# A change to a kernel

A Trainium2 kernel in raw Bass. Each change is traced through the code before it is run; then its result is given, and at the end why.

## The inputs

From the reference program:

~~~python
kernel_name = 'mk_prb_d1_jaxref_r8_e9d5bd'
_drawn_inputs = setup_inputs
def setup_inputs(seed: int=0):
    np.random.seed(seed)
    _w = jnp.asarray
    def _L0_attn_setup():
        import jax, jax.numpy as jnp
        import numpy as np
        EMB, KDIM, B, S = (128, 64, 8, 256)
        key = jax.random.key(seed)
        kx, kq, kk, kv1, kv2 = jax.random.split(key, 5)
        def xavier(k, shape):
            fan_in, fan_out = shape
            lim = (6.0 / (fan_in + fan_out)) ** 0.5
            return jax.random.uniform(k, shape, jnp.float32, -lim, lim)
        return {'x': jax.random.normal(kx, (B, S, EMB), jnp.float32), 'w_q': xavier(kq, (EMB, KDIM)), 'w_k': xavier(kk, (EMB, KDIM)), 'w_v1': xavier(kv1, (EMB, KDIM)), 'w_v2': xavier(kv2, (KDIM, EMB))}
    _L0_attn_in = _L0_attn_setup()
    def _L0_ffn_setup():
        import jax, jax.numpy as jnp
        import numpy as np
        E = 16
        H = 128
        F = 256
        TOP_K = 1
        B, S = (2, 128)
        key = jax.random.key(seed)
        ks = jax.random.split(key, 7)
        s = 0.02
        return {'hidden_states': jax.random.normal(ks[0], (B, S, H), jnp.float32), 'w_router': jax.random.normal(ks[1], (E, H), jnp.float32) * s, 'gate_up_proj': jax.random.normal(ks[2], (E, H, 2 * F), jnp.float32) * s, 'down_proj': jax.random.normal(ks[3], (E, F, H), jnp.float32) * s, 'w_gate': jax.random.normal(ks[4], (F, H), jnp.float32) * s, 'w_up': jax.random.normal(ks[5], (F, H), jnp.float32) * s, 'w_down': jax.random.normal(ks[6], (H, F), jnp.float32) * s}
    _L0_ffn_in = _L0_ffn_setup()
    _d = {'L0_attn_x': _L0_attn_in['x'], 'L0_attn_w_q': _L0_attn_in['w_q'], 'L0_attn_w_k': _L0_attn_in['w_k'], 'L0_attn_w_v1': _L0_attn_in['w_v1'], 'L0_attn_w_v2': _L0_attn_in['w_v2'], 'L0_ffn_w_router': _L0_ffn_in['w_router'], 'L0_ffn_gate_up_proj': _L0_ffn_in['gate_up_proj'], 'L0_ffn_down_proj': _L0_ffn_in['down_proj'], 'L0_ffn_w_gate': _L0_ffn_in['w_gate'], 'L0_ffn_w_up': _L0_ffn_in['w_up'], 'L0_ffn_w_down': _L0_ffn_in['w_down']}
    _x0 = _d['L0_attn_x']
    _d['L0_attn_x'] = jax.random.normal(jax.random.fold_in(jax.random.key(seed), 1), (4, 1024, 128), dtype=_x0.dtype)
    del _x0
    return _d
def setup_inputs(seed=0):
    import zlib
    import numpy as np
    out = dict(_drawn_inputs(seed))
    spreads = {}
    factors = {'L0_ffn_w_router': 8.0,
     'L0_ffn_gate_up_proj': 8.0,
     'L0_ffn_down_proj': 8.0,
     'L0_ffn_w_gate': 6.961,
     'L0_ffn_w_up': 6.905,
     'L0_ffn_w_down': 6.879}
    for name, (base, spread) in spreads.items():
        noise = np.random.default_rng([zlib.crc32(name.encode()), seed]).standard_normal(out[name].shape)
        drawn = base * np.exp(spread * noise) if base else spread * noise
        out[name] = jnp.asarray(drawn.astype(out[name].dtype))
    for name, factor in factors.items():
        out[name] = (out[name] * factor).astype(out[name].dtype)
    return out
~~~

## The kernel

This version passes the check below. Parts that the changes do not touch are left out, as marked.

~~~python
from contextlib import ExitStack
import numpy as np
import concourse.bass as bass
import concourse.mybir as mybir
from concourse.alu_op_type import AluOpType as ALU
ACT = mybir.ActivationFunctionType
AX = mybir.AxisListType
F32 = mybir.dt.float32
F32R = mybir.dt.float32r
BF16 = mybir.dt.bfloat16
I32 = mybir.dt.int32
U32 = mybir.dt.uint32
U16 = mybir.dt.uint16
P = 128
GT = 4
GC = GT * P
EPS = 1e-5
MASKED = -3.0e38
NO_TOKEN = 1 << 20
def build(nc, x, w_small, w_gate_up, w_down, scratch, y_rows, out):
    B, S, EMB = x.shape
    NT = B * S // P
    NG = NT // GT
    BT = S // P
    BG = BT // GT
    NE, FE = w_down.shape[1], w_down.shape[2]
    KD = 64
    FC = FE // P
    NS = scratch.shape[0] // P
    NP = NS // 2
    ID, SCORE, ROW = P, P + 1, P + 2
    VR = KD + NE
    EB = NE // B
# ... lines 34 to 40 left out
    WS = DOWN0 + FC * P
    assert w_small.shape[1] == WS
    STEPS = GT + 2 * GT
    with ExitStack() as ctx:
        top = [(nc.sbuf_base + 31) // 32 * 32]
        def size(shape, dt):
            n = 2 if dt in (BF16, U16) else 4
            for d in shape[1:]:
                n *= d
            return (n + 31) // 32 * 32
        def sb(name, shape, dt=F32):
            t = nc.alloc_sbuf_tensor_at(name, shape, dt, offset=top[0])
            top[0] += size(shape, dt)
            return t
        def overlay(start, parts):
            got = []
            for name, shape, dt in parts:
                got.append(nc.alloc_sbuf_tensor_at(name, shape, dt, offset=start))
                start += size(shape, dt)
            return got, start
# ... lines 61 to 63 left out
        rows = sb("rows", [P, NT, ROW])
        rows_end = top[0]
        qk_all = sb("qk_all", [P, NT * P])
        vr_all = sb("vr_all", [P, NT, VR])
        weh = sb("weh", [P, NE, 2 * FE], F32R)
        we_raw = nc.alloc_sbuf_tensor_at("we_raw", [P, NE, 2 * FE], F32, offset=top[0])
        wel = sb("wel", [P, NE, 2 * FE], F32R)
        wed = sb("wed", [P, NE, FE])
        identf = sb("identf", [P, P])
        wv2 = sb("wv2", [P, P])
        identb = sb("identb", [P, P], BF16)
        causal = sb("causal", [P, P], BF16)
        before = sb("before", [P, P], BF16)
# ... lines 77 to 86 left out
        total, diff, sq, m2, both, var = [sb(f"ln{i}", [P, BT]) for i in range(6)]
# ... lines 88 to 106 left out
        att_start = top[0]
# ... lines 108 to 118 left out
        hot_size = 2 * size([P, BT, NE], F32) + size([P, BT], F32)
        hot_eq, hot_sel, hot_first = a[2 * XB + 2 * FC:]
        c, c_end = overlay(att_start, [(f"prob{i}", [P, (i + 1) * P], F32) for i in PROB_ORDER]
                           + [(f"pt{n}", [P, GC], F32) for n in range(PTS)]
                           + [(f"mixed{g}", [P, GC], F32) for g in range(BG)])
        prob, pt, mixed = [c[PROB_ORDER.index(i)] for i in range(BT)], c[BT:BT + PTS], c[BT + PTS:]
        (rt_over,), b_end = overlay(c_end, [("rt_over", [1, NS, NE], F32)])
        d, d_end = overlay(rows_start, [(f"xeh{q}", [P, 2, P], F32R) for q in range(2)]
                           + [(f"xel{q}", [P, 2, P], F32R) for q in range(2)]
                           + [(f"esg{q}", [P, 2, FE], F32) for q in range(2)]
                           + [(f"eh{q}", [P, 2, FE], F32) for q in range(2)]
                           + [(f"eht{q}", [P, 2, FC, P], F32) for q in range(2)])
        xeh, xel, esg, eh, eht = [d[2 * n:2 * n + 2] for n in range(5)]
# ... lines 132 to 134 left out
        assert max(a_end, b_end, y_end, last_end) <= nc.sbuf_usable_end, (a_end, b_end, y_end, nc.sbuf_usable_end)
        def psum(name, cols):
            return ctx.enter_context(nc.psum_tensor(name, [P, cols], F32))
        big = [psum(f"big{n}", 2 * GC) for n in range(2)]
        mid = [psum(f"mid{n}", GC) for n in range(2)]
        acc = [psum(f"acc{n}", GC) for n in range(2)]
        right = big[1][:, GC:2 * GC]
        def sem(name, n=None):
            if n is None:
                return ctx.enter_context(nc.semaphore(name))
            return [ctx.enter_context(nc.semaphore(f"{name}{i}")) for i in range(n)]
        x_group_loaded = sem("x_group_loaded", 2)
        x_loaded, we_loaded, wed_loaded = sem("x_loaded", B), sem("we_loaded", B), sem("wed_loaded")
        ws_loaded = sem("ws_loaded")
        blanked, scratch_blank = sem("blanked"), sem("scratch_blank")
        const_made, const_step = sem("const_made"), sem("const_step")
        ws_split, ws_hi = sem("ws_split"), sem("ws_hi")
        wv2_loaded = sem("wv2_loaded")
        mixed_kept, mixed_out = sem("mixed_kept", 2), sem("mixed_out", 2)
        last_kept, last_out, left_done = sem("last_kept"), sem("last_out"), sem("left_done")
        ln_step, var_ready, rstd_ready = sem("ln_step"), sem("var_ready"), sem("rstd_ready")
        xn_ready, xt_done = sem("xn_ready", 2), sem("xt_done", 2)
        xt_kept = sem("xt_kept", 2)
        xth_ready, xtl_ready = sem("xth_ready", 2), sem("xtl_ready", 2)
        vr_done, vr_kept = sem("vr_done", 2), sem("vr_kept", 2)
        qk_done, qk_kept = sem("qk_done", 2), sem("qk_kept", 2)
# ... lines 161 to 172 left out
        pt_done, pt_ready, pv_done = sem("pt_done"), sem("pt_ready"), sem("pv_done")
        rden_ready, att_added, out_written = sem("rden_ready"), sem("att_added", 2), sem("out_written")
# ... lines 175 to 180 left out
        y_back, y_summed, last_summed = sem("y_back", 2 * B), sem("y_summed"), sem("last_summed")
# ... lines 182 to 187 left out
        def score_block(i):
            at = (i % 2) * GC if i < GT else 0
            return big[i // 2 if i < GT else i % 2], at
        def weighed(b, g, r):
            if b == B - 1 and g == 1:
                return acc[1][:, 0:P] if r == GT - 1 else big[r // 2][:, r % 2 * GC:r % 2 * GC + P]
            return acc[g][:, r * P:(r + 1) * P]
        def xt_bank(g):
            return g if g < 2 else 0 if g == 2 else 1
        def flat(ap):
            return ap.rearrange("p a b -> p (a b)")
        def spread(ap, n):
            return ap[:, :, None].to_broadcast([ap.shape[0], ap.shape[1], n])
        def repeat(ap, n):
            return ap[:, None, :].to_broadcast([ap.shape[0], n, ap.shape[1]])
        def live(p):
            return 0 <= p < NP
        SENT = [sum(used_tiles for used_tiles in ([2] * (NP - 1) + [1])[r::NY]) for r in range(NY)]
        def rows_at(p):
            return big[0] if isinstance(p, int) and p == 0 else mid[0]
        def used(p):
            return 1 if isinstance(p, int) and p == NP - 1 else 2
        @block.sync
        def _(sp):
            def load_x(b):
                sp.dma_start(res[:, b * BT:(b + 1) * BT, :], x_tiles[:, b * BT:(b + 1) * BT, :]
                             ).then_inc(x_loaded[b], 16)
            def load_x_group(u):
                t = slice(u * GT, (u + 1) * GT)
                sp.dma_start(res[:, t, :], x_tiles[:, t, :]).then_inc(x_group_loaded[u], 16)
# ... lines 218 to 220 left out
            def load_weights(b):
                e = slice(b * EB, (b + 1) * EB)
                sp.dma_start(we_raw[:, e, :], w_gate_up[:, e, :]).then_inc(we_loaded[b], 16)
# ... lines 224 to 232 left out
            def load_raw(b):
                col = b * S
                for half in range(2):
                    at_half = slice(half * KD, (half + 1) * KD)
                    sp.dma_start(q_raw[at_half, :], qk_all[0:KD, bass.ds(col, S)]).then_inc(raw_ready, 16)
                    sp.dma_start(k_raw[b % 2][at_half, :], qk_all[KD:P, bass.ds(col, S)]
                                 ).then_inc(raw_ready, 16)
            def store(t):
                sp.dma_start(out_tiles[:, bass.ds(t, GT), :], res[:, bass.ds(t, GT), :]).then_inc(out_written, 16)
# ... lines 242 to 256 left out
            def load_rows(first_slot, q):
                sp.dma_start(xe[q][:, :, :],
                             scratch[bass.ds(first_slot, 2 * P), :].rearrange("(v p) r -> p v r", p=P)
                             ).then_inc(xe_loaded[q], 16)
            def load_info(n):
                first = n * INFO * P
                sp.dma_start(slot_info[:, n * INFO:(n + 1) * INFO, :],
                             scratch[first:first + INFO * P, ID:ROW].rearrange("(t p) r -> p t r", p=P)
                             ).then_inc(info_loaded[n], 16)
# ... lines 266 to 284 left out
            sp.wait_ge(ey_done, NP)
            for g in READ_ORDER:
                t = slice(g * GT, (g + 1) * GT)
                sp.dma_start(expert_out[:, t, :], y_groups[g]).then_inc(y_back[g], 16)
            for g in range(ON_POOL):
                sp.wait_ge(y_summed, g + 1)
                store(g * GT)
            for g in DVE_ORDER[BG:]:
                sp.wait_ge(last_summed, DVE_ORDER.index(g) + 1)
                store(g * GT)
            sp.wait_ge(att_added[0], FIRST + B)
            store((B - 1) * BT)
            for t0, t1 in LAST_STORES:
                sp.wait_ge(last_added, t1)
                t = slice(NT - GT + t0, NT - GT + t1)
                sp.dma_start(out_tiles[:, t, :], res[:, t, :]).then_inc(out_written, 16)
            sp.wait_ge(out_written, 16 * (B * BG - 1 + len(LAST_STORES)))
            sp.wait_ge(scratch_blank, 16)
        @block.gpsimd
        def _(pool):
# ... lines 305 to 311 left out
            def rsqrt(b, u):
                half = slice(u * GT, (u + 1) * GT)
                t = slice(b % 2 * BT + u * GT, b % 2 * BT + (u + 1) * GT)
                pool.wait_ge(var_ready, b + 2 if b else u + 1)
                pool.tensor_tensor(rstd[:, t], var[:, half], minus_half[:, half], ALU.pow).then_inc(rstd_ready, 1)
            pool.memset(identb[:, :], 0.0).then_inc(const_step, 1)
            pool.memset(causal[:, :], 0.0).then_inc(const_step, 1)
# ... lines 319 to 348 left out
            def weights_lo(t):
                pool.wait_ge(weh_ready, ((t + 1) * LOW_PIECE - 1) // (2 * FE) + 1)
                cols = slice(t * LOW_PIECE, (t + 1) * LOW_PIECE)
                experts = slice(ON_DVE, NE)
                pool.tensor_tensor(flat(wel[:, experts, :])[:, cols], flat(we_raw[:, experts, :])[:, cols],
                                   flat(weh[:, experts, :])[:, cols].bitcast(F32), ALU.subtract
                                   ).then_inc(wel_ready, 1)
# ... lines 356 to 372 left out
            for t in range(NT):
# ... lines 374 to 377 left out
                weights_lo(t)
            def last_keys_hi(first, stop):
                pool.tensor_copy(k_hi[:, first:stop], k_raw[0][:, first:stop]).then_inc(k_hi_pieces, 1)
            def last_keys_lo(first, stop, n):
                pool.wait_ge(k_hi_pieces, n)
                last = pool.tensor_tensor(k_lo[:, first:stop], k_raw[0][:, first:stop],
                                          k_hi[:, first:stop].bitcast(F32), ALU.subtract)
                if first < S // 2 <= stop or stop == S:
                    last.then_inc(k_lo_ready, 1)
            def k_column(n):
                return K_FIRST + n * K_PIECE
# ... lines 389 to 392 left out
            for p in range(NP):
# ... lines 394 to 396 left out
                for t in range(2 * p, 2 * p + used(p)):
                    pool.indirect_dma_start(y_rows, bass.IndirectOffsetOnAxis(ap=slot_info[:, t, 0:1].bitcast(U32), axis=0),
                                            y[p % NY][:, t % 2, :], None, bounds_check=NT * P - 1,
                                            oob_is_err=False).then_inc(y_sent[p % NY], 16)
                    if k_column(t) < S:
                        last_keys_hi(k_column(t), k_column(t + 1))
                    if t and k_column(t - 1) < S:
                        last_keys_lo(k_column(t - 1), k_column(t), t + 1)
            for g in range(ON_POOL):
                t = slice(g * GT, (g + 1) * GT)
                pool.wait_ge(att_added[g % BG], FIRST + g // BG + 1)
                pool.wait_ge(y_back[g], 16)
                pool.tensor_tensor(flat(res[:, t, :]), flat(res[:, t, :]), flat(expert_out[:, t, :]), ALU.add
                                   ).then_inc(y_summed, 1)
        @block.vector
        def _(dve):
            mean_e, m2_e, mean_o, m2_o = (stats[:, :, i] for i in (1, 2, 4, 5))
            def ln_tiles(b, u):
                if u is None:
                    return slice(0, BT), b * (BT + 6) + 6
                return slice(u * GT, (u + 1) * GT), u * (GT + 6)
            def statistics(b, tiles):
                if not (isinstance(b, int) and b == 0):
                    dve.wait_ge(rstd_ready, 2 * b)
                for t in tiles:
                    dve.bn_stats(stats[:, t, :], flat(res[:, bass.ds(b * BT + t, 1), :])
                                 ).then_inc(ln_step, 1)
            def statistics_2(b, u=None):
                t, n0 = ln_tiles(b, u)
                dve.wait_ge(ln_step, n0 + (BT if u is None else GT))
                dve.tensor_tensor(total[:, t], mean_e[:, t], mean_o[:, t], ALU.add).then_inc(ln_step, 1)
                dve.tensor_tensor(diff[:, t], mean_e[:, t], mean_o[:, t], ALU.subtract).then_inc(ln_step, 1)
                dve.tensor_tensor(m2[:, t], m2_e[:, t], m2_o[:, t], ALU.add).then_inc(ln_step, 1)
            def statistics_3(b, u=None):
                t, n0 = ln_tiles(b, u)
                dve.wait_ge(ln_step, n0 + (BT if u is None else GT) + 3)
                if u is None:
                    for n in range(2):
# ... lines 435 to 438 left out
            def statistics_4(b, u=None):
                t, n0 = ln_tiles(b, u)
                dve.wait_ge(ln_step, n0 + (BT if u is None else GT) + 5)
                dve.scalar_tensor_tensor(out=both[:, t], in0=sq[:, t], scalar=P / 4, in1=m2[:, t], op0=ALU.mult,
                                         op1=ALU.add).then_inc(ln_step, 1)
            def statistics_5(b, u=None):
                t, n0 = ln_tiles(b, u)
                dve.wait_ge(ln_step, n0 + (BT if u is None else GT) + 6)
                dve.tensor_scalar(var[:, t], both[:, t], 1.0 / P, EPS, ALU.mult, ALU.add).then_inc(var_ready, 1)
# ... lines 448 to 456 left out
            def xt_lo(g):
                b, u = g // 2, g % 2
                dve.wait_ge(xth_ready[u], b + 1)
                dve.tensor_tensor(xtl[g % XB][:, :], qk_all[:, g * GC:(g + 1) * GC], xth[g % XB][:, :].bitcast(F32), ALU.subtract
                                  ).then_inc(xtl_ready[u], 1)
            def hidden(g, c):
                dve.wait_ge(sg_ready[c], g + 1)
                if g < NG - 1:
                    dve.wait_ge(ffn_done, FIRST + g)
                dve.tensor_tensor((h if g < NG - 1 else h_last)[c][:, :], sg[c][:, :], big[c][:, GC:2 * GC], ALU.mult).then_inc(h_ready[c], 1)
            def add_shared(g):
                b, u = g // 2, g % 2
                dve.wait_ge(ffn_done, FIRST + g + 1)
                r = flat(res[:, bass.ds(g * GT, GT), :])
                dve.tensor_tensor(r, acc[u][:, :], r, ALU.add).then_inc(shared_added[u], 1)
            def top_logit(g):
                b, u = g // 2, g % 2
                dve.wait_ge(vr_kept[u], FIRST + b + 1)
                dve.tensor_reduce(highest[:, bass.ds(g * GT, GT)], vr_all[:, bass.ds(g * GT, GT), KD:VR], AX.X,
                                  ALU.max).then_inc(top_ready, 1)
            def to_score():
                dve.wait_ge(tanh_ready, 1)
                dve.tensor_scalar(rows[:, :, SCORE], score[:, :], 0.5, 0.5, ALU.mult, ALU.add).then_inc(score_ready, 1)
# ... lines 480 to 496 left out
            def group_statistics(u):
                dve.wait_ge(x_group_loaded[u], 16)
                statistics(0, range(u * GT, (u + 1) * GT))
                for part in (statistics_2, statistics_3, statistics_4, statistics_5):
                    part(0, u)
            def batch_statistics(b):
                dve.wait_ge(x_loaded[b], 16)
                statistics(b, range(BT))
                for part in (statistics_2, statistics_3, statistics_4, statistics_5):
                    part(b)
# ... lines 507 to 547 left out
            def weights_lo(e):
                dve.wait_ge(weh_ready, NE - ON_DVE + e + 1)
                dve.tensor_tensor(flat(wel[:, e:e + 1, :]), flat(we_raw[:, e:e + 1, :]),
                                  flat(weh[:, e:e + 1, :]).bitcast(F32), ALU.subtract).then_inc(wel_ready, 1)
            def split_q_lo(b, half):
                cols = slice(half * S // 2, (half + 1) * S // 2)
                dve.wait_ge(q_hi_ready, 2 * b + half + 1)
                dve.scalar_tensor_tensor(out=q_hl[KD:P, cols], in0=q_raw[KD:P, cols], scalar=float(KD) ** -0.5,
                                         in1=q_hl[KD:P, cols].bitcast(F32), op0=ALU.mult, op1=ALU.subtract
                                         ).then_inc(q_lo_ready, 1)
            def split_k_hi(b, half):
                cols = slice(half * S // 2, (half + 1) * S // 2)
                dve.wait_ge(raw_ready, 64 * b + 64)
                dve.wait_ge(s_done, FIRST + b * BT)
                dve.tensor_copy(k_hi[:, cols], k_raw[b % 2][:, cols]).then_inc(k_hi_ready, 1)
            def split_k_lo(b, half):
                cols = slice(half * S // 2, (half + 1) * S // 2)
                dve.wait_ge(k_hi_ready, 2 * (b if b < B - 2 else b - 1) + half + 1)
                dve.tensor_tensor(k_lo[:, cols], k_raw[b % 2][:, cols], k_hi[:, cols].bitcast(F32), ALU.subtract
                                  ).then_inc(k_lo_ready, 1)
            def split_k(b, half):
                split_k_hi(b, half)
                split_k_lo(b, half)
            def sum_tiles(part):
                dve.wait_ge(onehot_ready, B)
                e = slice(part * NE // 2, (part + 1) * NE // 2)
                dve.tensor_tensor_scan(flat(upto_tile[:, e, :]), flat(same_expert[:, e, :]), flat(onehot[:, e, :]),
                                       0.0, ALU.mult, ALU.add).then_inc(tiles_summed, 1)
# ... lines 576 to 586 left out
            def place_tokens():
                dve.wait_ge(ranked, 1)
                dve.tensor_reduce(rt_slots[:, :], mid[0][:, :].rearrange("p (e t) -> p t e", t=NT), AX.X,
                                  ALU.max).then_inc(ranks_used, 1)
                dve.wait_ge(ranks_used, 1)
                dve.tensor_scalar(slot[:, :], rt_slots[:, :], -CHOSEN, None, ALU.add).then_inc(slots_ready, 1)
# ... lines 593 to 642 left out
            weights_lo(2)
            def row_max(b, *tiles):
                for i in tiles:
                    highest_score(b, i)
            def highest_score(b, i):
                dve.wait_ge(s_done, FIRST + b * BT + i + 1)
                buf, at = score_block(i)
                dve.tensor_reduce(negmax[:, i:i + 1], buf[:, at:at + (i + 1) * P], AX.X, ALU.max,
                                  negate=True).then_inc(max_ready, 1)
            def sums(b):
                dve.wait_ge(exp_done, FIRST + b * BT + BT)
                for g in range(BG):
                    dve.wait_ge(att_added[g], FIRST + b)
                dve.reciprocal(rden[:, :], den[:, :]).then_inc(rden_ready, 1)
            def add_returned(g):
                tiles = slice(g * GT, (g + 1) * GT)
                if g < BG * (B - 1):
                    dve.wait_ge(att_added[g % BG], FIRST + g // BG + 1)
                dve.wait_ge(y_back[g], 16)
                dve.tensor_tensor(flat(res[:, tiles, :]), flat(res[:, tiles, :]), flat(expert_out[:, tiles, :]),
                                  ALU.add).then_inc(last_summed, 1)
            def keep_mixed(b, g):
                dve.wait_ge(pv_done, FIRST + b * STEPS + (STEPS if g else GT))
                dve.tensor_copy(mixed[g][:, :], acc[g][:, :]).then_inc(mixed_kept[g], 1)
            def add_attention(b, g):
                if b == B - 1:
                    dve.wait_ge(last_summed, DVE_ORDER.index(b * BG + g) + 1)
                dve.wait_ge(rden_ready, FIRST + b + 1)
                dve.wait_ge(mixed_out[g], b + 1)
                for t in range(GT):
                    r = flat(res[:, b * BT + g * GT + t:b * BT + g * GT + t + 1, :])
                    last = dve.scalar_tensor_tensor(
                        out=r, in0=weighed(b, g, t), scalar=rden[:, g * GT + t:g * GT + t + 1],
                        in1=r, op0=ALU.mult, op1=ALU.add)
                last.then_inc(att_added[g], 1)
            def add_last(t):
                if t == 0:
                    dve.wait_ge(last_summed, DVE_ORDER.index(B * BG - 1) + 1)
                    dve.wait_ge(rden_ready, FIRST + B)
                dve.wait_ge(last_out, t + 1)
                r = flat(res[:, NT - GT + t:NT - GT + t + 1, :])
                dve.scalar_tensor_tensor(out=r, in0=weighed(B - 1, 1, t), scalar=rden[:, GT + t:GT + t + 1],
                                         in1=r, op0=ALU.mult, op1=ALU.add).then_inc(last_added, 1)
            def rows_lo(p, q):
                dve.wait_ge(xeh_ready, p + 1)
                n = used(p)
                dve.tensor_tensor(flat(xel[q][:, 0:n, :]), rows_at(p)[:, 0:n * P],
                                  flat(xeh[q][:, 0:n, :]).bitcast(F32), ALU.subtract).then_inc(xel_ready, 1)
            hidden(NG - 1, 0)
            weights_lo(3)
# ... lines 693 to 726 left out
            def keep_hidden(p, q):
                dve.wait_ge(eht_done, p + 1)
                dve.wait_ge(ey_done, max(p - 1, 0))
                n = used(p)
                dve.tensor_copy(eht[q][:, 0:n, :, :].rearrange("p v c t -> p (v c t)"),
                                mid[1][:, 0:n * FC * P]).then_inc(eht_ready, 1)
# ... lines 733 to 769 left out
            split_k_hi(3, 1)
            row_max(3, 0)
            split_k_lo(3, 1)
            sums(2)
            row_max(3, 1, 2)
            split_q_lo(3, 1)
            row_max(3, 3, 4, 5)
            add_attention(2, 0)
            row_max(3, 6, 7)
            keep_mixed(2, 1)
            add_returned(DVE_ORDER[0])
            add_attention(2, 1)
            add_returned(DVE_ORDER[1])
            sums(3)
            add_returned(DVE_ORDER[2])
            add_returned(DVE_ORDER[3])
            add_attention(3, 0)
            add_last(0)
            add_last(1)
            add_last(2)
            add_last(3)
        @block.scalar
        def _(act):
            def keep_xt(g):
                b, u = g // 2, g % 2
                act.wait_ge(xt_done[u], FIRST + b + 1)
                act.copy(qk_all[:, g * GC:(g + 1) * GC], acc[xt_bank(g)][:, :]).then_inc(xt_kept[u], 1)
            def xt_hi(g):
                b, u = g // 2, g % 2
                act.wait_ge(xt_kept[u], b + 1)
                if g >= XB:
                    act.wait_ge(gu_done[1], g - XB + 1)
                act.copy(xth[g % XB][:, :], qk_all[:, g * GC:(g + 1) * GC]).then_inc(xth_ready[u], 1)
            def keep_logits(g):
                b, u = g // 2, g % 2
                act.wait_ge(vr_done[u], b + 1)
                act.copy(flat(vr_all[:, g * GT:(g + 1) * GT, :]), mid[0][:, 0:GT * VR]).then_inc(vr_kept[u], 1)
            def keep_qk(g):
                b, u = g // 2, g % 2
                act.wait_ge(qk_done[u], b + 1)
                act.copy(qk_all[:, g * GC:(g + 1) * GC], mid[1][:, :]).then_inc(qk_kept[u], 1)
            def gate(g, c):
                act.wait_ge(gu_done[c], g + 1)
                act.wait_ge(h_ready[c], FIRST + g)
                act.activation(sg[c][:, :], big[c][:, 0:GC], ACT.Silu).then_inc(sg_ready[c], 1)
            def score_tanh():
                act.wait_ge(top_ready, NG)
                act.activation(score[:, :], highest[:, :], ACT.Tanh, scale=0.5).then_inc(tanh_ready, 1)
            def weights_hi(e):
                act.wait_ge(we_loaded[e // EB], 16)
                act.copy(flat(weh[:, e:e + 1, :]), flat(we_raw[:, e:e + 1, :])).then_inc(weh_ready, 1)
            def split_q_hi(b, half):
                cols = slice(half * S // 2, (half + 1) * S // 2)
                act.wait_ge(raw_ready, 64 * b + 64)
                act.wait_ge(s_done, FIRST + b * BT)
                act.mul(q_hl[:, cols], q_raw[:, cols], float(KD) ** -0.5).then_inc(q_hi_ready, 1)
            def load_table(function):
                act.activation(table_use[:, :], minus_half[:, 0:1], function)
# ... lines 828 to 899 left out
            def exp(b, *tiles):
                for i in tiles:
                    exponential(b, i)
            def exponential(b, i):
                act.wait_ge(max_ready, b * BT + i + 1)
                if not (isinstance(b, int) and b == 0):
                    act.wait_ge(pt_done, FIRST + (b - 1) * STEPS + (i if i < GT else GT + i) + 1)
                act.wait_ge(rden_ready, FIRST + b)
                buf, at = score_block(i)
                act.activation(prob[i][:, 0:(i + 1) * P], buf[:, at:at + (i + 1) * P], ACT.Exp,
                               bias=negmax[:, i:i + 1], accum_out=den[:, i:i + 1]).then_inc(exp_done, 1)
            def rows_hi(p, q):
                act.wait_ge(xet_done, p + 1)
                n = used(p)
                act.copy(flat(xeh[q][:, 0:n, :]), rows_at(p)[:, 0:n * P]).then_inc(xeh_ready, 1)
            def keep_pt(b, *steps):
                for n in steps:
                    _, c0 = block_of(n)
                    act.wait_ge(pt_done, FIRST + b * STEPS + n + 1)
                    if b or n >= PTS:
                        act.wait_ge(pv_done, FIRST + b * STEPS + n + 1 - PTS)
                    act.copy(pt[n % PTS][:, c0:GC], mid[n % 2][:, c0:GC]).then_inc(pt_ready, 1)
            def keep_mixed(b, g):
                act.wait_ge(pv_done, FIRST + b * STEPS + (STEPS if g else GT))
                act.copy(mixed[g][:, :], acc[g][:, :]).then_inc(mixed_kept[g], 1)
            def keep_last(part):
                if part == 0:
                    act.wait_ge(left_done, 1)
                else:
                    act.wait_ge(pv_done, FIRST + B * STEPS)
                cols = slice(part * GC // 2, (part + 1) * GC // 2)
                act.copy(mixed[1][:, cols], (right if part else acc[1])[:, cols]).then_inc(last_kept, 1)
            exp(0, 0, 1, 2, 3, 4)
            keep_pt(0, 0)
            exp(0, 5)
            keep_pt(0, 1)
            exp(0, 6)
            keep_pt(0, 2)
# ... lines 938 to 969 left out
            def keep_rows(p):
                act.wait_ge(ey_done, p + 1)
                r, sent = p % NY, p // NY
                if sent:
                    act.wait_ge(y_sent[r], 32 * sent)
                n = used(p)
                act.copy(flat(y[r][:, 0:n, :]), acc[0][:, 0:n * P]).then_inc(y_ready, 1)
            def step(p, q):
                if live(p - 2):
                    keep_rows(p - 2)
                expert_gate(p, q)
                rows_hi(p + 2, q)
                if p == 3:
                    split_q_hi(B - 2, 0)
                if p == 5:
                    split_q_hi(B - 2, 1)
# ... lines 986 to 1016 left out
            exp(3, 6)
            keep_pt(3, 0, 1)
            exp(3, 7)
            keep_pt(3, 2, 3)
            keep_mixed(3, 0)
            keep_pt(3, 4, 5, 6, 7, 8, 9, 10, 11)
            keep_last(0)
            keep_last(1)
        @block.tensor
        def _(pe):
            def product(dst, weights, moving):
                (wh, wl), (mh, ml) = weights, moving
                pe.matmul(dst, wh, mh, start=True, stop=False)
                pe.matmul(dst, wh, ml, start=False, stop=False)
                return pe.matmul(dst, wl, mh, start=False, stop=True)
            def small(a0, a1):
                return wsh[:, a0 - QK0:a1 - QK0], wsl[:, a0 - QK0:a1 - QK0]
            def warm_up(n):
                for _ in range(n):
                    pe.transpose(mid[0][:, 0:P], identf[:, :], identf[:, :])
            def transpose_x(g):
                b, u = g // 2, g % 2
                for t in range(GT):
                    pe.wait_ge(xn_ready[u], b * GT + t + 1)
                    last = pe.transpose(acc[xt_bank(g)][:, t * P:(t + 1) * P], rows[:, g * GT + t, 0:P], identf[:, :])
                last.then_inc(xt_done[u], 1)
# ... lines 1043 to 1050 left out
            def project_qk(g):
                b, u = g // 2, g % 2
                pe.wait_ge(xtl_ready[u], b + 1)
                pe.wait_ge(qk_kept[1 - u], FIRST + b + u)
                product(mid[1][:, :], small(QK0, QK0 + P), (xth[g % XB][:, :], xtl[g % XB][:, :])
                        ).then_inc(qk_done[u], 1)
# ... lines 1057 to 1064 left out
            def down_half(g, half):
                b, u = g // 2, g % 2
                if half == 0:
                    pe.wait_ge(shared_added[u], FIRST + b)
                    for c in range(FC):
                        pe.wait_ge(h_ready[c], FIRST + g + 1)
                for t in range(half * GT // 2, (half + 1) * GT // 2):
                    for c in range(FC):
                        cols = slice(t * P, (t + 1) * P)
                        last = pe.matmul(acc[u][:, cols], (h if g < NG - 1 else h_last)[c][:, cols],
                                         ws_raw[:, DOWN0 + c * P:DOWN0 + (c + 1) * P], start=c == 0,
                                         stop=c == FC - 1)
                if half:
                    last.then_inc(ffn_done, 1)
            def down(g, between=None):
                down_half(g, 0)
                if between:
                    between()
                down_half(g, 1)
# ... lines 1084 to 1117 left out
            def count():
                pe.wait_ge(const_made, CONSTS)
                pe.wait_ge(tiles_summed, 2)
                pe.wait_ge(vr_kept[1], FIRST + B)
                pe.matmul(mid[0][:, 0:NE], onesb[:, :], upto_tile[:, :, NT - 1], start=True, stop=True
                          ).then_inc(counted, 1)
            def rank():
                pe.wait_ge(starts_step, 4)
                pe.matmul(mid[0][:, :], before[:, :], flat(onehot[:, :, :]), start=True, stop=False)
                pe.matmul(mid[0][:, :], onesb[:, :], flat(upto_tile[:, :, :]), start=False, stop=False)
                pe.matmul(mid[0][:, :], chosen[:, :], flat(onehot[:, :, :]), start=False, stop=False)
                pe.matmul(mid[0][:, :], per_row[:, :], spread(starts_b[:, :], NT), start=False, stop=True
                          ).then_inc(ranked, 1)
# ... lines 1131 to 1144 left out
            def experts(p, q):
                if q == 0:
                    word[0] = pe.value_load(words[0:1, bass.ds(p // 2, 1)])
                e = [pe.snap((word[0] >> (4 * q + n) * CODE) & (NE - 1)) for n in range(4)]
                return e[:2], e[2:]
# ... lines 1150 to 1161 left out
            def scores(b, *tiles):
                for i in tiles:
                    score(b, i)
            def score(b, i):
# ... lines 1166 to 1170 left out
                if b == B - 2 and i < GT:
                    pe.wait_ge(eh_ready, NP - 1 + i // 2)
                pe.wait_ge(exp_done, FIRST + b * BT + (-1, -1, 0, 0, 2, 4, 5, 6)[i] if b or i > 1 else FIRST)
                buf, at = score_block(i)
                q = q_hl[:, i * P:(i + 1) * P]
# ... lines 1176 to 1183 left out
            def transposes(b, *steps):
                for n in steps:
                    kb, c0 = block_of(n)
                    g = 0 if n < GT else 1
                    if b == 0 and n == 0:
                        pe.wait_ge(ranks_used, 1)
                    pe.wait_ge(pt_ready, FIRST + max(b * STEPS + n - 1, 0))
                    if b == 1 and n == LATER + 1:
                        pe.wait_ge(xel_ready, NP)
                    if b == 1 and n == LATER + 2:
                        pe.wait_ge(eht_ready, NP)
                    for r in range(c0 // P, GT):
                        pe.wait_ge(exp_done, FIRST + b * BT + g * GT + r + 1)
                        last = pe.transpose(mid[n % 2][:, r * P:(r + 1) * P],
                                            prob[g * GT + r][:, kb * P:(kb + 1) * P], identf[:, :])
                    last.then_inc(pt_done, 1)
            def weigh(b, *steps):
                for n in steps:
                    kb, c0 = block_of(n)
                    g = 0 if n < GT else 1
                    if kb == 0:
                        pe.wait_ge(att_added[g], FIRST + b)
                        if b == 0:
                            pe.wait_ge(shared_added[g], FIRST + B)
                        if b == B - 2:
                            pe.wait_ge(y_ready, NP)
                    pe.wait_ge(pt_ready, FIRST + b * STEPS + n + 1)
                    half = kb % 2 * KD
                    pe.matmul(acc[g][half:half + KD, c0:GC], flat(vr_all[:, b * BT + kb:b * BT + kb + 1, 0:KD]),
                              pt[n % PTS][:, c0:GC], start=kb < 2, stop=True, skip_group_check=True
                              ).then_inc(pv_done, 1)
            def weigh_last(side, *steps):
                for n in steps:
                    kb, c0 = block_of(n)
                    if kb == 0 and side == 0:
                        pe.wait_ge(att_added[1], FIRST + B - 1)
                    pe.wait_ge(pt_ready, FIRST + (B - 1) * STEPS + n + 1)
                    half = kb % 2 * KD
                    first, stop = (c0, GC // 2) if side == 0 else (max(c0, GC // 2), GC)
                    dst = acc[1][half:half + KD, first:stop] if side == 0 else right[half:half + KD, first:stop]
                    last = pe.matmul(dst, flat(vr_all[:, (B - 1) * BT + kb:(B - 1) * BT + kb + 1, 0:KD]),
                                     pt[n % PTS][:, first:stop], start=kb < 2, stop=True, skip_group_check=True)
                    if side:
                        last.then_inc(pv_done, 1)
                    elif n == 2 * GT + 1:
                        last.then_inc(left_done, 1)
            def to_output(b, g, r):
                keys = KD if g == 0 and r == 0 else P
                return pe.matmul(weighed(b, g, r), mixed[g][0:keys, r * P:(r + 1) * P], wv2[0:keys, :], start=True,
                                 stop=True, skip_group_check=True)
            def outputs(b, g):
                if b == 0 and g == 0:
                    pe.wait_ge(wv2_loaded, 16)
                pe.wait_ge(mixed_kept[g], b + 1)
                for r in range(GT):
                    last = to_output(b, g, r)
                last.then_inc(mixed_out[g], 1)
            def last_output(r):
                pe.wait_ge(last_kept, r // 2 + 1)
                to_output(B - 1, 1, r).then_inc(last_out, 1)
            down_half(NG - 2, 0)
            scores(0, 0, 1)
            down_half(NG - 2, 1)
            scores(0, 2, 3, 4)
            down_half(NG - 1, 0)
# ... lines 1249 to 1289 left out
            def gate_up(p, q, v, e):
                if v == 0:
                    pe.wait_ge(xel_ready, p + 1)
                    pe.wait_ge(eh_ready, max(p - 1, 0))
                w = [flat(m[:, bass.ds(e[v], 1), :]) for m in (weh, wel)]
                product(big[q][:, v * GC:(v + 1) * GC], (xeh[q][:, v, :], xel[q][:, v, :]), w
                        ).then_inc(egu_done, 1)
# ... lines 1297 to 1382 left out
            transposes(2, 10, 11)
            scores(3, 7)
            transposes(3, 0)
            weigh(2, 8, 9)
            transposes(3, 1)
            weigh(2, 10, 11)
            weigh(3, 0, 1)
            transposes(3, 2)
            outputs(2, 1)
            transposes(3, 3, 4)
            weigh(3, 2, 3)
            transposes(3, 5)
            outputs(3, 0)
            transposes(3, 6, 7)
            weigh_last(0, 4, 5)
            weigh_last(1, 4, 5)
            transposes(3, 8, 9)
            weigh_last(0, 6, 7)
            weigh_last(1, 6, 7)
            transposes(3, 10, 11)
            weigh_last(0, 8, 9)
            weigh_last(1, 8, 9, 10, 11)
            last_output(0)
            last_output(1)
            last_output(2)
            last_output(3)
CONSTS = 14
LOW_PIECE = 64
PIECES = 32
ON_DVE = 12
LAST_STORES = ((0, GT - 1), (GT - 1, GT))
PTS = 4
PROB_ORDER = (0, 1, 2, 7, 3, 4, 5, 6)
XB = 3
CHOSEN = float(1 << 20)
ROUND = float(1 << 30)
CODE = 4
NY = 5
INFO = 8
K_FIRST, K_PIECE = 376, 18
ON_POOL = 4
READ_ORDER = (0, 6, 1, 7, 2, 4, 3, 5)
DVE_ORDER = (6, 7, 4, 5)
FLY = 4
LATER = 7
FIRST = 1
def block_of(n):
    kb = n if n < GT else n - GT
    return kb, (kb if n < GT else max(kb - GT, 0)) * P
def kernel(L0_attn_x, L0_attn_w_q, L0_attn_w_k, L0_attn_w_v1, L0_attn_w_v2, L0_ffn_w_router,
# ... lines 1433 to 1436 left out
    F = L0_ffn_w_down.shape[1]
    E = L0_ffn_down_proj.shape[0]
# ... lines 1439 to 1450 left out
    args = [nc.dram_tensor(n, a.shape, F32, kind="ExternalInput").ap() for n, a in arrays.items()]
    scratch = nc.dram_tensor("scratch", (slot_tiles * P, P + 2), F32, kind="Internal").ap()
    y_rows = nc.dram_tensor("y_rows", (n_tokens, P), F32, kind="Internal").ap()
    out = nc.dram_tensor("out", x.shape, F32, kind="ExternalOutput").ap()
# ... lines 1455 to 1457 left out
~~~

## The check

Each version is built for the chip and then run in the instruction-level simulator with its race detector on. The run must end, and the outputs must be finite and agree with the reference within bounds. A version can fail by a data race, a semaphore race, a deadlock, NaN or inf, wrong values, a read of memory that it has not written, or a refusal by the build. The simulator fills memory that was never written with NaN and refuses most reads of bytes that still belong to an earlier tile.

## Change 1, to the kernel above

~~~diff
--- before.py
+++ after.py
@@ -67,6 +67,7 @@
         vr_all = sb("vr_all", [P, NT, VR])
         weh = sb("weh", [P, NE, 2 * FE], F32R)
         we_raw = nc.alloc_sbuf_tensor_at("we_raw", [P, NE, 2 * FE], F32, offset=top[0])
+        wel_start = top[0]
         wel = sb("wel", [P, NE, 2 * FE], F32R)
         wed = sb("wed", [P, NE, FE])
         identf = sb("identf", [P, P])
@@ -122,6 +123,10 @@
                            + [(f"pt{n}", [P, GC], F32) for n in range(PTS)]
                            + [(f"mixed{g}", [P, GC], F32) for g in range(BG)])
         prob, pt, mixed = [c[PROB_ORDER.index(i)] for i in range(BT)], c[BT:BT + PTS], c[BT + PTS:]
+        pth, _ = overlay(att_start + sum(size([P, (i + 1) * P], F32) for i in PROB_ORDER),
+                         [(f"pth{n}", [P, GC], F32R) for n in range(PTS)])
+        v, _ = overlay(wel_start, [("v_hl", [P, BT, P], F32R)] + [(f"ptl{n}", [P, GC], F32R) for n in range(PTS)])
+        v_hl, ptl = v[0], v[1:]
         (rt_over,), b_end = overlay(c_end, [("rt_over", [1, NS, NE], F32)])
         d, d_end = overlay(rows_start, [(f"xeh{q}", [P, 2, P], F32R) for q in range(2)]
                            + [(f"xel{q}", [P, 2, P], F32R) for q in range(2)]
@@ -138,7 +143,6 @@
         big = [psum(f"big{n}", 2 * GC) for n in range(2)]
         mid = [psum(f"mid{n}", GC) for n in range(2)]
         acc = [psum(f"acc{n}", GC) for n in range(2)]
-        right = big[1][:, GC:2 * GC]
         def sem(name, n=None):
             if n is None:
                 return ctx.enter_context(nc.semaphore(name))
@@ -151,7 +155,8 @@
         ws_split, ws_hi = sem("ws_split"), sem("ws_hi")
         wv2_loaded = sem("wv2_loaded")
         mixed_kept, mixed_out = sem("mixed_kept", 2), sem("mixed_out", 2)
-        last_kept, last_out, left_done = sem("last_kept"), sem("last_out"), sem("left_done")
+        last_kept, last_out = sem("last_kept", 2), sem("last_out")
+        v_hi_ready, v_lo_ready, ptl_ready = sem("v_hi_ready"), sem("v_lo_ready"), sem("ptl_ready")
         ln_step, var_ready, rstd_ready = sem("ln_step"), sem("var_ready"), sem("rstd_ready")
         xn_ready, xt_done = sem("xn_ready", 2), sem("xt_done", 2)
         xt_kept = sem("xt_kept", 2)
@@ -194,6 +199,10 @@
             return acc[g][:, r * P:(r + 1) * P]
         def xt_bank(g):
             return g if g < 2 else 0 if g == 2 else 1
+        def pt_bank(b, n):
+            if b == B - 1 and n >= GT and n % PTS >= 2:
+                return big[0][:, n % PTS % 2 * GC:(n % PTS % 2 + 1) * GC]
+            return mid[n % 2]
         def flat(ap):
             return ap.rearrange("p a b -> p (a b)")
         def spread(ap, n):
@@ -288,9 +297,6 @@
                 sp.dma_start(expert_out[:, t, :], y_groups[g]).then_inc(y_back[g], 16)
             for g in range(ON_POOL):
                 sp.wait_ge(y_summed, g + 1)
-                store(g * GT)
-            for g in DVE_ORDER[BG:]:
-                sp.wait_ge(last_summed, DVE_ORDER.index(g) + 1)
                 store(g * GT)
             sp.wait_ge(att_added[0], FIRST + B)
             store((B - 1) * BT)
@@ -402,6 +408,11 @@
                         last_keys_hi(k_column(t), k_column(t + 1))
                     if t and k_column(t - 1) < S:
                         last_keys_lo(k_column(t - 1), k_column(t), t + 1)
+            v_last = vr_all[:, (B - 1) * BT:B * BT, 0:KD]
+            pool.tensor_copy(v_hl[:, :, 0:KD], v_last).then_inc(v_hi_ready, 1)
+            pool.wait_ge(v_hi_ready, 1)
+            pool.tensor_tensor(v_hl[:, :, KD:P], v_last, v_hl[:, :, 0:KD].bitcast(F32), ALU.subtract
+                               ).then_inc(v_lo_ready, 1)
             for g in range(ON_POOL):
                 t = slice(g * GT, (g + 1) * GT)
                 pool.wait_ge(att_added[g % BG], FIRST + g // BG + 1)
@@ -661,6 +672,17 @@
                 dve.wait_ge(y_back[g], 16)
                 dve.tensor_tensor(flat(res[:, tiles, :]), flat(res[:, tiles, :]), flat(expert_out[:, tiles, :]),
                                   ALU.add).then_inc(last_summed, 1)
+            def pt_lo(*steps):
+                for n in steps:
+                    _, c0 = block_of(n)
+                    dve.wait_ge(pt_ready, FIRST + (B - 1) * STEPS + n + 1)
+                    if n >= PTS:
+                        dve.wait_ge(pv_done, FIRST + (B - 1) * STEPS + n + 1 - PTS)
+                    dve.tensor_tensor(ptl[n % PTS][:, c0:GC], pt_bank(B - 1, n)[:, c0:GC],
+                                      pth[n % PTS][:, c0:GC].bitcast(F32), ALU.subtract).then_inc(ptl_ready, 1)
+            def keep_right():
+                dve.wait_ge(pv_done, FIRST + B * STEPS)
+                dve.tensor_copy(mixed[1][:, GC // 2:GC], acc[1][:, GC // 2:GC]).then_inc(last_kept[1], 1)
             def keep_mixed(b, g):
                 dve.wait_ge(pv_done, FIRST + b * STEPS + (STEPS if g else GT))
                 dve.tensor_copy(mixed[g][:, :], acc[g][:, :]).then_inc(mixed_kept[g], 1)
@@ -773,17 +795,22 @@
             sums(2)
             row_max(3, 1, 2)
             split_q_lo(3, 1)
-            row_max(3, 3, 4, 5)
+            row_max(3, 3)
+            add_returned(DVE_ORDER[0])
+            row_max(3, 4, 5)
             add_attention(2, 0)
             row_max(3, 6, 7)
+            pt_lo(0, 1)
             keep_mixed(2, 1)
-            add_returned(DVE_ORDER[0])
+            pt_lo(2, 3)
+            add_returned(DVE_ORDER[1])
             add_attention(2, 1)
-            add_returned(DVE_ORDER[1])
+            pt_lo(4)
             sums(3)
-            add_returned(DVE_ORDER[2])
-            add_returned(DVE_ORDER[3])
+            pt_lo(5, 6, 7)
             add_attention(3, 0)
+            pt_lo(8, 9, 10, 11)
+            keep_right()
             add_last(0)
             add_last(1)
             add_last(2)
@@ -918,17 +945,14 @@
                     act.wait_ge(pt_done, FIRST + b * STEPS + n + 1)
                     if b or n >= PTS:
                         act.wait_ge(pv_done, FIRST + b * STEPS + n + 1 - PTS)
-                    act.copy(pt[n % PTS][:, c0:GC], mid[n % 2][:, c0:GC]).then_inc(pt_ready, 1)
+                    kept = pth if b == B - 1 else pt
+                    act.copy(kept[n % PTS][:, c0:GC], pt_bank(b, n)[:, c0:GC]).then_inc(pt_ready, 1)
             def keep_mixed(b, g):
                 act.wait_ge(pv_done, FIRST + b * STEPS + (STEPS if g else GT))
                 act.copy(mixed[g][:, :], acc[g][:, :]).then_inc(mixed_kept[g], 1)
-            def keep_last(part):
-                if part == 0:
-                    act.wait_ge(left_done, 1)
-                else:
-                    act.wait_ge(pv_done, FIRST + B * STEPS)
-                cols = slice(part * GC // 2, (part + 1) * GC // 2)
-                act.copy(mixed[1][:, cols], (right if part else acc[1])[:, cols]).then_inc(last_kept, 1)
+            def keep_left():
+                act.wait_ge(pv_done, FIRST + B * STEPS)
+                act.copy(mixed[1][:, 0:GC // 2], acc[1][:, 0:GC // 2]).then_inc(last_kept[0], 1)
             exp(0, 0, 1, 2, 3, 4)
             keep_pt(0, 0)
             exp(0, 5)
@@ -1020,8 +1044,7 @@
             keep_pt(3, 2, 3)
             keep_mixed(3, 0)
             keep_pt(3, 4, 5, 6, 7, 8, 9, 10, 11)
-            keep_last(0)
-            keep_last(1)
+            keep_left()
         @block.tensor
         def _(pe):
             def product(dst, weights, moving):
@@ -1192,9 +1215,11 @@
                         pe.wait_ge(xel_ready, NP)
                     if b == 1 and n == LATER + 2:
                         pe.wait_ge(eht_ready, NP)
+                    if b == B - 1 and n >= 2:
+                        pe.wait_ge(ptl_ready, n - 3 if n >= 2 * GT else min(n, GT + 1) - 1)
                     for r in range(c0 // P, GT):
                         pe.wait_ge(exp_done, FIRST + b * BT + g * GT + r + 1)
-                        last = pe.transpose(mid[n % 2][:, r * P:(r + 1) * P],
+                        last = pe.transpose(pt_bank(b, n)[:, r * P:(r + 1) * P],
                                             prob[g * GT + r][:, kb * P:(kb + 1) * P], identf[:, :])
                     last.then_inc(pt_done, 1)
             def weigh(b, *steps):
@@ -1212,23 +1237,23 @@
                     pe.matmul(acc[g][half:half + KD, c0:GC], flat(vr_all[:, b * BT + kb:b * BT + kb + 1, 0:KD]),
                               pt[n % PTS][:, c0:GC], start=kb < 2, stop=True, skip_group_check=True
                               ).then_inc(pv_done, 1)
-            def weigh_last(side, *steps):
+            def weigh_last(*steps):
                 for n in steps:
                     kb, c0 = block_of(n)
-                    if kb == 0 and side == 0:
-                        pe.wait_ge(att_added[1], FIRST + B - 1)
+                    g = 0 if n < GT else 1
+                    dst = acc[g][:, c0:GC]
+                    if kb == 0:
+                        pe.wait_ge(att_added[g], FIRST + B - 1)
+                    if n == 0:
+                        pe.wait_ge(v_lo_ready, 1)
                     pe.wait_ge(pt_ready, FIRST + (B - 1) * STEPS + n + 1)
-                    half = kb % 2 * KD
-                    first, stop = (c0, GC // 2) if side == 0 else (max(c0, GC // 2), GC)
-                    dst = acc[1][half:half + KD, first:stop] if side == 0 else right[half:half + KD, first:stop]
-                    last = pe.matmul(dst, flat(vr_all[:, (B - 1) * BT + kb:(B - 1) * BT + kb + 1, 0:KD]),
-                                     pt[n % PTS][:, first:stop], start=kb < 2, stop=True, skip_group_check=True)
-                    if side:
-                        last.then_inc(pv_done, 1)
-                    elif n == 2 * GT + 1:
-                        last.then_inc(left_done, 1)
+                    pe.matmul(dst, v_hl[:, kb, :], pth[n % PTS][:, c0:GC], start=kb == 0, stop=False,
+                              skip_group_check=True)
+                    pe.wait_ge(ptl_ready, n + 1)
+                    pe.matmul(dst, v_hl[:, kb, :], ptl[n % PTS][:, c0:GC], start=False, stop=True,
+                              skip_group_check=True).then_inc(pv_done, 1)
             def to_output(b, g, r):
-                keys = KD if g == 0 and r == 0 else P
+                keys = KD if b < B - 1 and g == 0 and r == 0 else P
                 return pe.matmul(weighed(b, g, r), mixed[g][0:keys, r * P:(r + 1) * P], wv2[0:keys, :], start=True,
                                  stop=True, skip_group_check=True)
             def outputs(b, g):
@@ -1239,7 +1264,7 @@
                     last = to_output(b, g, r)
                 last.then_inc(mixed_out[g], 1)
             def last_output(r):
-                pe.wait_ge(last_kept, r // 2 + 1)
+                pe.wait_ge(last_kept[r // 2], 1)
                 to_output(B - 1, 1, r).then_inc(last_out, 1)
             down_half(NG - 2, 0)
             scores(0, 0, 1)
@@ -1386,22 +1411,19 @@
             weigh(2, 8, 9)
             transposes(3, 1)
             weigh(2, 10, 11)
-            weigh(3, 0, 1)
+            weigh_last(0, 1)
             transposes(3, 2)
             outputs(2, 1)
             transposes(3, 3, 4)
-            weigh(3, 2, 3)
+            weigh_last(2, 3)
             transposes(3, 5)
             outputs(3, 0)
             transposes(3, 6, 7)
-            weigh_last(0, 4, 5)
-            weigh_last(1, 4, 5)
+            weigh_last(4, 5)
             transposes(3, 8, 9)
-            weigh_last(0, 6, 7)
-            weigh_last(1, 6, 7)
+            weigh_last(6, 7)
             transposes(3, 10, 11)
-            weigh_last(0, 8, 9)
-            weigh_last(1, 8, 9, 10, 11)
+            weigh_last(8, 9, 10, 11)
             last_output(0)
             last_output(1)
             last_output(2)
@@ -1420,9 +1442,9 @@
 NY = 5
 INFO = 8
 K_FIRST, K_PIECE = 376, 18
-ON_POOL = 4
+ON_POOL = 6
 READ_ORDER = (0, 6, 1, 7, 2, 4, 3, 5)
-DVE_ORDER = (6, 7, 4, 5)
+DVE_ORDER = (6, 7)
 FLY = 4
 LATER = 7
 FIRST = 1
~~~

### Trace

1. The diff, hunk by hunk.
- `wel_start` records the offset of `wel`.
- `pth` (4 × 2048 B, F32R) is laid over the `pt` bytes. `v_hl` (4096 B) and `ptl` (4 × 2048 B) are laid over the start of `wel`.
- `right` and `left_done` go. `last_kept` becomes two semaphores. `v_hi_ready`, `v_lo_ready` and `ptl_ready` are new.
- `pt_bank` sends batch 3 steps 6, 7, 10 and 11 to `big[0]`, and the others to `mid[n % 2]`.
- SP loses the stores of `DVE_ORDER[BG:]`. Pool gains the V split and two more result groups.
- DVE gains `pt_lo` and `keep_right`, and its tail is reordered. ACT writes `pth` in batch 3 and has `keep_left`.
- PE has new `ptl_ready` waits, a two-matmul `weigh_last`, `keys` = P in batch 3, and an indexed `last_kept`.
- `ON_POOL` = 6, `DVE_ORDER` = (6, 7).

2. Constants: B=4, BT=8, GT=4, GC=512, STEPS=12, FIRST=1. `wel` is 16·512·4 = 32768 B; the new overlay takes 12288 B, the bytes of experts 0 to 5. The top of SBUF does not grow. `pth` starts after the eight prob sizes, exactly where `pt0` starts in `c`.

3. Is `wel` still read when `v_hl` is written? Pool's copy follows every `indirect_dma_start` that reads `y`. The wait before it is in left-out lines 394 to 396. `y` is filled by `keep_rows`, after `act.wait_ge(ey_done, p + 1)`; for the last p that follows PE's last `gate_up`. Any valid ordering of the scatter therefore also orders the copy. For `ptl`, `pt_lo(0)` waits `pt_ready` 38, an ACT copy behind a PE transpose; matmuls complete in program order, so `gate_up` is finished. The placement of `expert_out` is in left-out lines (132 to 134 perhaps), so its overlap with `wel` cannot be excluded from print.

4. V split. `v_last` is [128, 8, 64] of `vr_all`, tiles 24 to 31, written by `keep_logits` long before; PE's `count` waits on `vr_kept[1]` before any expert work. The high copy rounds to F32R, Pool waits `v_hi_ready` 1, and then writes the low columns. Both are SBUF operands, legal on Pool. All 128 columns of each block are written before `v_lo_ready`, and `weigh_last(0)` waits for it.

5. Mathematics of `weigh_last`. With M=128, partitions 0-63 receive v_hi·(p_hi+p_lo) and 64-127 receive v_lo·(p_hi+p_lo). The old code put even and odd key blocks in those halves and multiplied by the 128-row `wv2`, which only works if its halves are equal; so the halves sum rightly again. For g=0, r=0 the lower half is now needed, and `keys` gives P for b=3.

6. Accumulation flags. Steps 0 and 4 have kb=0 and c0=0, so `start` covers all 512 columns; every later matmul has start=False. Between steps 0-3 on `acc[0]` only `outputs(2, 1)` intervenes, on `acc[1]`. For 4-11 nothing else writes `acc[1]`. `outputs(3, 0)` goes to `acc[0]`. No foreign clear reaches an open group.

7. Bank reuse by transposes. The `ptl_ready` waits are 1, 2, 3, 4 for n=2..5; 4, 4 for n=6, 7; 5, 6, 7, 8 for n=8..11. Last reader of the same bank: n=2 needs step 0 (value 1), n=5 needs 3 (4), n=8 needs 4 (5), n=9 needs 5 (6), n=10 needs 6 (7), n=11 needs 7 (8). Each matches. ACT's read precedes DVE's through `pt_ready`.

8. Could n=6 overwrite `big[0]` under exp(3,6)? Its own first `exp_done` wait is only 30. Yet PE already passed `exp_done` 33 in transposes(3,4), r=3, which covers exp 6 and 7. Score 7 lies in `big[1]`. That closes the question.

9. Slots of `pth` and `ptl`. ACT for n=0 waits `pv_done` 34, hence weigh(2,8), the last user of `pt0`. For n=4 it waits 38, weigh_last(0), which itself waited `ptl_ready` 1, so DVE has read `pth0` and PE has read both. `pt_lo(4)` waits 38 too. At n=11 both wait 45, which is step 7. `ptl` operands: one PSUM input, one SBUF input, SBUF output; legal.

10. Deadlock, run by hand. PE: score(3,7), transposes(3,0), weigh(2,8,9), transposes(3,1), weigh(2,10,11). ACT keeps 0 and 1. DVE has row_max(3,7), which needs only the issued score, then pt_lo(0,1). PE's weigh_last(0,1) therefore goes through: `att_added[0]` 4 came from add_attention(2,0) earlier. DVE keep_mixed(2,1) waits `pv_done` 37, satisfied by weigh(2,11). Transposes(3,2) and outputs(2,1) follow. `pt_lo(2)` needs `pt_ready` 40; ACT has passed exp(3,7). Transposes(3,4) needs `ptl_ready` 3, available. weigh_last(2,3) raises `pv_done` to 41, which releases ACT's keep_mixed(3,0), and then outputs(3,0).

11. Continuation. Transposes(3,6,7) need `pt_ready` 42 and 43, copies 4 and 5, whose `pv_done` waits are 38 and 39. weigh_last(4) needs `att_added[1]` 4: add_attention(2,1) precedes pt_lo(4) and needs `mixed_out[1]` 3 and `rden_ready` 4, raised by sums(2) earlier on DVE. sums(3) needs exps and both `att_added` at 4. pt_lo(5,6,7) need copies up to `pt_ready` 45. add_attention(3,0) needs `mixed_out[0]` 4, already issued. pt_lo(8..11) follow copies whose `pv_done` waits reach 45, while PE runs weigh_last(6,7) before transposes 10 and 11. No cycle appears.

12. The early add_returned(6). It needs `y_back[6]`; all scatters depend on `y_ready`, and PE already waited `y_ready` NP at weigh(2,0). The groups 6 and 7 take no attention wait, and the adds commute. add_attention(3,0) waits `last_summed` 1, add_last waits 2; both indices exist.

13. Pool groups 4 and 5 wait `att_added[0]` and `[1]` at 4, which are batch 2's. Stores: 6 + 1 + 2 = 9, and the final wait is 16·(7+2)=144. Equal.

14. The tail. `keep_left` on ACT and `keep_right` on DVE both wait `pv_done` 49 and read `acc[1]`, columns 0:256 and 256:512: one bank, same partitions, unordered. Do they conflict? The Trainium skill's PSUM page says that ScalarE and VectorE reads of one bank × quadrant at once raise PSUM_COLLISION on the chip, read against read included. The bytes are disjoint and neither access writes, so a byte race does not exist; whether the simulator's checker flags two reads is not shown by any printed line. This is a real hazard that stays open.

15. Tail writes. last_output(0,1) write the `big[0]` banks after `last_kept[0]`, which implies `pv_done` 49 and thus all `pt_lo` reads finished. last_output(2) waits `last_kept[1]`; last_output(3) overwrites `acc[1][:, 0:128]` after both halves were kept. The add_last reads have separate banks for the four outputs.

16. Semaphores: each new one has one incrementing engine, monotone. `left_done` and `right` have no surviving use in the printed code.

17. Weighing. Values, counts and order hold. The riskiest reuse is `pth`/`ptl`, closed by `pe.wait_ge(ptl_ready, n + 1)` ahead of `pv_done`. What remains is the read/read bank overlap of step 14, possible as a reported bank conflict, and the unseen place of `expert_out`. The forecast is a pass, with a bank conflict as the chief alternative.

Verdict before the run: it passes the check (chance of passing: 70 in 100).

### Result

The version failed with a data race.

~~~text
PsumBankConflict: PSUM bank conflict (core 0): Activation READ(acc1) and the earlier DVE READ(acc1) both use PSUM bank 7, partitions 0-31, and nothing orders them: the earlier instruction is DVE instruction #359 and engine Activation is only synchronized with DVE instructions through #358.
Prior Instruction I-1587 : DVE TensorCopy wait:S[pv_done]>=49 out=[dt.float32@mixed1_134_set+256:[[512, 128], [1, 256]]] in=[dt.float32@acc1_set+256:[[512, 128], [1, 256]]]  update:S[last_kept1]++1
Current Instruction I-2267 : ACT TensorCopy wait:S[pv_done]>=49 out=[dt.float32@mixed1_134_set:[[512, 128], [1, 256]]] in=[dt.float32@acc1_set:[[512, 128], [1, 256]]]  update:S[last_kept0]++1
~~~

## Trying a fix

Step 14 found this fault. The current instruction is ACT's `keep_left` and the prior one DVE's `keep_right`; both wait only for `pv_done` 49 and read `acc1`, bank 7. One must wait for the other; DVE can use `last_kept[0]`, already incremented by ACT's read.

~~~diff
--- before.py
+++ after.py
@@ -683,4 +683,5 @@
             def keep_right():
                 dve.wait_ge(pv_done, FIRST + B * STEPS)
+                dve.wait_ge(last_kept[0], 1)
                 dve.tensor_copy(mixed[1][:, GC // 2:GC], acc[1][:, GC // 2:GC]).then_inc(last_kept[1], 1)
             def keep_mixed(b, g):
~~~

DVE now reads `acc[1]` only after ACT's copy has completed. No cycle arises: `keep_left` needs `pv_done` 49, whose last `ptl_ready` comes from `pt_lo(11)`, ahead of `keep_right`. `last_kept[0]` still gets one increment, and `last_output(0)` uses `big[0]`, another bank. What remains is a fault the early stop hid, such as the unprinted place of `expert_out` or the final values; that risk seems small. Chance of passing: 88 in 100.

The patched version passed the check.

The run confirms that the order closes the conflict and that no further fault shows in the simulator; the patched version was not run on a chip. The patch cures the fault and gives up the overlap of the two copies. "One must wait for the other" is too strict: one engine for both copies, or separate banks, would also do. The printed code shows no other place to mend.

## Why change 1 failed

The deciding rule is in the Trainium skill's PSUM page: two engines on one bank × quadrant must be ordered, reads against reads included, whichever columns they take. The page reports error 1004 and mostly wrong data for colliding readers, so a chip would be harmed whenever the two copies overlap (not run). Before the change, ACT alone ran both copies, and `right` lay in another bank than `acc[1]`.

The trace in hindsight. Step 14 found the exact pair and cited the right rule, then left it open because "whether the simulator's checker flags two reads is not shown by any printed line". Step 17 weighed it as merely possible and forecast a pass. Yet the check lists a data race as a failure, so an unordered pair under that rule was enough to forecast one.

Step 7 asked about ACT and DVE on one bank and closed it correctly, since `pt_lo` waits on `pt_ready`. The copies of step 14 have no such wait, and that contrast should have decided the verdict. In step 3 the place of `expert_out` stayed unseen; the patched version keeps that overlay, and its pass shows no fault there in the simulator.

To carry over. When a change splits the evacuation of one PSUM bank between ScalarE and VectorE, look for an order between any two accesses that share a quadrant of that bank, by a semaphore or a chain of waits, even if both only read and their columns are disjoint. A shared start condition orders neither after the other.
